# A change to a kernel

A Trainium2 kernel in raw Bass. Each change is traced through the code before it is run; then its result is given, and at the end why.

## The inputs

The reference program's inputs, by name, type and shape:

~~~text
x: float32 [8, 256, 256]
ctx_1024: float32 [8, 256, 256]
mask_BxSxS2_ff1: float32 [8, 256, 256]
mask_BxS2_ff1: float32 [8, 256]
L0_xattn_W_k: float32 [256, 256]
L0_xattn_b_k: float32 [256]
L0_xattn_W_o: float32 [256, 256]
L0_xattn_b_o: float32 [256]
L0_ffn_ln_scale: float32 [256]
L0_ffn_ln_bias: float32 [256]
L0_ffn_gate_w: float32 [8, 256]
L0_ffn_Wg: float32 [8, 256, 512]
L0_ffn_Wu: float32 [8, 256, 512]
L0_ffn_Wd: float32 [8, 512, 256]
L0_ffn_sWg: float32 [256, 512]
L0_ffn_sWu: float32 [256, 512]
L0_ffn_sWd: float32 [512, 256]
~~~

## The kernel

This version passes the check below. Parts that the changes do not touch are left out, as marked.

~~~python
from contextlib import ExitStack
import concourse.bass as bass
from concourse import mybir
from concourse.alu_op_type import AluOpType as ALU
ACT = mybir.ActivationFunctionType
AX = mybir.AxisListType
F32 = mybir.dt.float32
F16 = mybir.dt.float16
BF16 = mybir.dt.bfloat16
I32 = mybir.dt.int32
U32 = mybir.dt.uint32
P = 128
B, S, D = 8, 256, 256
QT = S // P
DC = D // P
T = B * QT
N = B * S
E, TOP_K = 8, 2
I = 512
IC = I // P
CH = D * I // P
ET = N * TOP_K // P + E - 1
ROW = D + 2
LN_EPS = 1e-5
EPS = 1e-5
# ... lines 26 to 33 stand in the diff
        eng.wait_ge(sem, count)
def alone(eng, passed):
    eng.sem_inc(passed, 1)
def xattn_moe_kernel(nc, x, ctx_kd, ctx_dk, cell_mask, seq_mask, wk_t, wo_t, b_o, cols, experts, dispatch, out):
    with ExitStack() as stack:
        def sb(name, shape, dt=F32):
            return stack.enter_context(nc.sbuf_tensor(name, shape, dt))
        def sem(name):
            return stack.enter_context(nc.semaphore(name))
        bank = [stack.enter_context(nc.psum_tensor(f"bank{i}", [P, 512], F32)) for i in range(8)]
# ... lines 44 to 52 left out
        gate_hi = sb("gate_hi", [P, DC, E], F16)
        gate_lo = sb("gate_lo", [P, DC, E], F16)
        ident = sb("ident", [P, P])
        ones_b = sb("ones_b", [P, P], BF16)
        before = sb("before", [P, P], BF16)
        desc = sb("desc", [P, E, T])
        tile_no = sb("tile_no", [1, ET, E], BF16)
        tiny = sb("tiny", [P, 1])
        x1 = sb("x1", [P, T, D])
        rows = sb("rows", [P, T, ROW])
        xt_hi = sb("xt_hi", [P, T, DC, P], F16)
        xt_lo = sb("xt_lo", [P, T, DC, P], F16)
        mv3 = sb("mv3", [P, T, 2])
# ... lines 66 to 73 left out
        xln, x_t, k_t, p, p_t, a_t, xf = [two(slot[i]) for i in range(8, 15)]
# ... lines 75 to 101 left out
        def by_tile(ap):
            return ap.rearrange("p e t -> p t e")
        logit, eq, one1, one2, tmp, expo, cols_incl, offs, zero_first = [et(i) for i in range(9)]
        both = sb("both", [P, E, T], BF16)
        small = sb("small", [P, 12, T])
        ve3, r03, r23, rs3, nm3, m1, mx, m2, z, e2, w1, w2 = [small[:, i, :] for i in range(12)]
        sg_c = sb("sg_c", [P, 2, E])
        n_e = sb("n_e", [P, 4, E])
        n_int = sb("n_int", [P, 2, E], I32)
        posf = sb("posf", [P, T])
        pos = [sb(f"pos{i}", [P, T], U32) for i in range(2)]
        te_cmp = slot[13][0:1, 0:ET * E].rearrange("p (i e) -> p i e", e=E)
        te_f = slot[13][0:1, 320:320 + 2 * ET].rearrange("p (a i) -> p a i", a=2)
        te = sb("te", [1, ET], I32)
# ... lines 116 to 127 left out
        consts_made = sem("consts_made")
# ... lines 129 to 139 left out
        rinv_ready, x1_ready = sem("rinv_ready"), sem("x1_ready")
        stats_ready, mv_ready, ve_ready, ln_ready, r0_ready, nt_ready = (
            sem("stats_ready"), sem("mv_ready"), sem("ve_ready"), sem("ln_ready"), sem("r0_ready"), sem("nt_ready"))
        dve_passed, pool_passed = sem("dve_passed"), sem("pool_passed")
        row_ready, mvx_ready = sem("row_ready"), sem("mvx_ready")
        xf_ready, st3_ready, mv3_ready, txf_done, xhi_ready, xlo_ready, lg_done = (
            sem("xf_ready"), sem("st3_ready"), sem("mv3_ready"), sem("txf_done"), sem("xhi_ready"),
            sem("xlo_ready"), sem("lg_done"))
        whi_ready, wlo_ready = sem("whi_ready"), sem("wlo_ready")
        route = sem("route")
        d_ready, expo_ready, ve3_ready, r03_ready, both_ready, cum_done, pos_ready = (
            sem("d_ready"), sem("expo_ready"), sem("ve3_ready"), sem("r03_ready"), sem("both_ready"),
            sem("cum_done"), sem("pos_ready"))
        w_ready = sem("w_ready")
# ... lines 154 to 168 left out
        def _(sp):
            def load_x(b, q):
                at_least(sp, xln_ready, b - 1)
                at_least(sp, xb_ready, b - 1)
                sp.dma_start(x_in[q], ix(x_v, b)).then_inc(x_loaded[q], 16)
            def load_dk(b, q):
                at_least(sp, k_done, b - 1)
                sp.dma_start(c_dk[q], ix(dk_v, b)).then_inc(dk_loaded[q], 16)
            def load_kd(b, q):
                at_least(sp, a_done, b - 1)
                sp.dma_start(c_kd[q], ix(kd_v, b)).then_inc(kd_loaded[q], 16)
            def load_mask(b, q):
                at_least(sp, logm_ready, b - 1)
                sp.dma_start(cm[q], ix(cm_v, b)).then_inc(cm_loaded[q], 16)
            def load_seq(b):
                at_least(sp, seqm_ready, b)
                sp.dma_start(sm[:, :], seq_mask[bass.ds(b, 1), :].to_broadcast([P, S])).then_inc(sm_loaded, 16)
            def load_chunk(c, q):
                at_least(sp, wlo_ready, c - 1)
                sp.dma_start(stage[q][:, :], experts[bass.ds(c, 1)].rearrange("o p d -> (o p) d")
                             ).then_inc(w_loaded[q], 16)
            load_x(0, 0)
            load_dk(0, 0)
            sp.dma_start(wk[:, :, :], wk_t.rearrange("(c p) q -> p c q", p=P)).then_inc(wk_in, 16)
            load_mask(0, 0)
            load_seq(0)
            sp.dma_start(col[:, :, :], cols).then_inc(cols_in, 16)
            sp.dma_start(bo[:, :], b_o.to_broadcast([P, D])).then_inc(cols_in, 16)
# ... lines 197 to 201 left out
            sp.dma_start(wo[:, :, :], wo_t.rearrange("(c p) o -> p c o", p=P)).then_inc(wo_in, 16)
            load_chunk(1, 1)
            load_kd(1, 1)
            sp.wait_ge(consts_made, 3)
            sp.dma_start(out_v[T], rows[:, T - 1, 0:D]).then_inc(pads_written, 16)
            def pad(b):
                sp.dma_start(disp_v[bass.ds(b * PADS, PADS)].rearrange("i p r -> p i r"),
                             pad_row.rearrange("p (o r) -> p o r", o=1).to_broadcast([P, PADS, ROW])
                             ).then_inc(pads_written, 16)
            def loads(b, q):
                if not isinstance(b, int) or b + 2 < B:
                    load_x(b + 2, q)
# ... lines 214 to 225 stand in the diff
                b = sp.snap(turn * 2 + 2)
                loads(b, 0)
# ... lines 228 to 253 stand in the diff
            load_rows(1, 1)
            for s in (T - 2, T - 1):
                store_shared(s, s % 2)
            load_rows(2, 2)
            load_rows(3, 3)
            with sp.Fori(0, (ET - 3 - 4) // 4) as turn:
                i = sp.snap(turn * 4 + 4)
# ... lines 261 to 265 left out
        def _(pool):
            pool.sem_inc(row_ready, 1)
            pool.memset(tiny[:, :], TINY).then_inc(consts_made, 1)
            pool.memset(pad_row, 0.0).then_inc(tri_zero, 1)
            pool.wait_ge(tri_zero, 1)
            pool.iota(rows[:, T - 1, D + 1:D + 2].bitcast(I32), pattern=[[1, 1]], base=N, channel_multiplier=1
                      ).then_inc(consts_made, 1)
            pool.memset(ident[:, :], 0.0).then_inc(tri_zero, 1)
            pool.wait_ge(tri_zero, 2)
            pool.affine_select(out=ident[:, :], in_=ident[:, :], compare_op=ALU.not_equal, fill=1.0, base=0,
                               pattern=[[-1, P]], channel_multiplier=1).then_inc(consts_made, 1)
# ... lines 277 to 281 left out
            def keep_row(c):
                pool.wait_ge(xf_ready, c + 1)
                pool.tensor_copy(rows[:, bass.ds(c * QT, QT), 0:D], xf).then_inc(row_ready, 1)
            def masks(b, q):
                pool.wait_ge(logm_made, b + 1)
                alone(pool, pool_passed)
                pool.tensor_scalar(cm[q], cm[q], 0.0, MASKED, ALU.is_le, ALU.mult).then_inc(pen_ready, 1)
                pool.wait_ge(seqm_ready, b + 1)
                pool.wait_ge(pen_ready, b + 1)
                pool.tensor_tensor(log_m[:, :, :], log_m[:, :, :], cm[q], ALU.add).then_inc(pen_added, 1)
# ... lines 292 to 297 left out
            pool.memset(ones, 1.0).then_inc(consts_made, 1)
            pool.memset(ones_b[:, :], 1.0).then_inc(consts_made, 1)
            pool.memset(before[:, :], 1.0).then_inc(tri_zero, 1)
            pool.wait_ge(tri_zero, 3)
            pool.affine_select(out=before[:, :], in_=before[:, :], compare_op=ALU.is_gt, fill=0.0, base=0,
                               pattern=[[1, P]], channel_multiplier=-1).then_inc(consts_made, 1)
            residual(1, 1)
            masks(0, 0)
            pool.iota(desc[:, :, :], pattern=[[-1, E], [0, T]], base=E, channel_multiplier=0,
                      allow_small_or_imprecise_dtypes=True).then_inc(consts_made, 1)
            pool.iota(tile_no[:, :, :], pattern=[[1, ET], [0, E]], base=0, channel_multiplier=0,
                      allow_small_or_imprecise_dtypes=True).then_inc(consts_made, 1)
# ... lines 310 to 352 left out
            pool.wait_ge(added, 16 * ET)
        @block.scalar
        def _(act):
            act.preload_act_table_set("natural_log_exp_and_others")
            def split_hi(c, q):
                act.wait_ge(w_loaded[q], 8 * (c - q) + 16)
                act.activation(w_hi[:, bass.ds(c * CH, CH)], stage[q][:, :], ACT.Copy, scale=SW
                               ).then_inc(whi_ready, 1)
            def rough_rstd(n, a, z_):
                act.wait_ge(ve_ready, n)
                act.activation(r0[:, a:z_], ve[:, a:z_], ACT.Ln).then_inc(ln_ready, 1)
                act.wait_ge(ln_ready, n)
                act.activation(r0[:, a:z_], r0[:, a:z_], ACT.Exp, scale=-0.5).then_inc(r0_ready, 1)
# ... lines 366 to 376 left out
            def x_out(b):
                act.wait_ge(tx_done, b + 1)
                act.activation(x_t, two(bank[0][:, :]), ACT.Copy).then_inc(xt_ready, 1)
            def p_out(c):
                act.wait_ge(tp_done, c + 1)
                act.activation(p_t, two(bank[3][:, :]), ACT.Copy).then_inc(pt_ready, 1)
            def a_out(c):
                act.wait_ge(a_done, c + 1)
                act.activation(a_t, two(bank[4][:, :]), ACT.Copy).then_inc(at_ready, 1)
            def xf_hi(c):
                act.wait_ge(txf_done, c + 1)
                act.activation(xt_hi[:, bass.ds(c * QT, QT), :, :],
                               bank[6][:, :].rearrange("p (t c q) -> p t c q", t=QT, c=DC), ACT.Copy, scale=SX
                               ).then_inc(xhi_ready, 1)
            def logs(b, q):
# ... lines 392 to 396 left out
                act.activation(sm_log[:, :], sm[:, :], ACT.Ln, bias=tiny[:, :]).then_inc(logm_made, 1)
            act.wait_ge(consts_made, 3)
            rough_rstd(1, 2, 4)
            act.wait_ge(cols_in, 32)
            def step(b, q):
                reg = not isinstance(b, int)
                if reg or 3 <= b:
                    xf_hi(b - 3)
                if reg or b < B:
                    logs(b, q)
# ... lines 407 to 416 stand in the diff
                    k_out(b)
                if reg or 1 <= b <= B:
# ... lines 419 to 440 stand in the diff
                act.activation(g_act, bank[2 * q][:, :], ACT.Silu, scale=1.0 / (SX * SW)).then_inc(act_ready, 1)
            def h_out(n):
                act.wait_ge(th_done, n + 1)
                at_least(act, d_done, n)
                act.activation(h_hi, bank[4][:, :], ACT.Copy).then_inc(hhi_ready, 1)
            def xe_out(i, q):
                act.wait_ge(tg_done, i + 1)
                act.activation(xe_hi[q], bank[6][:, 0:D].rearrange("p (c t) -> p c t", c=DC), ACT.Copy, scale=SX
                               ).then_inc(ghi_ready, 1)
            def y_out(n, r):
                act.wait_ge(d_done, n + 1)
# ... lines 452 to 474 stand in the diff
                    xe_out(i + 1, (k + 1) % 2)
                silu(i + T, k % 2)
                if y_too:
                    y_out(i + T - 1, (k + 3) % 4)
            expert(0, 0, y_too=False)
# ... lines 480 to 492 left out
        def _(dve):
            def split_lo(c, q):
                dve.wait_ge(whi_ready, c + 1)
                dve.scalar_tensor_tensor(w_lo[:, bass.ds(c * CH, CH)], stage[q][:, :], SW,
                                         w_hi[:, bass.ds(c * CH, CH)], ALU.mult, ALU.subtract
                                         ).then_inc(wlo_ready, 1)
            def seq_penalty(b):
                dve.wait_ge(logm_made, b + 1)
                dve.tensor_scalar(sm[:, :], sm[:, :], 0.0, MASKED, ALU.is_le, ALU.mult).then_inc(smp_ready, 1)
                dve.wait_ge(smp_ready, b + 1)
                dve.tensor_tensor(sm_log[:, :], sm_log[:, :], sm[:, :], ALU.add).then_inc(seqm_ready, 1)
            def add_mask_and_max(c):
# ... lines 505 to 507 left out
                dve.tensor_tensor(p, two(bank[2][:, :]), log_m[:, :, :], ALU.add).then_inc(s_masked, 1)
                dve.wait_ge(s_masked, c + 1)
                dve.tensor_reduce(nmax[:, :], p, AX.X, ALU.max, negate=True).then_inc(max_ready, 1)
            def norms(n, c, q1, b, q, meanwhile=None):
# ... lines 512 to 517 left out
                if c is not None:
                    dve.wait_ge(p_ready, c + 1)
                    dve.reciprocal(rinv[:, :], sums[q1][:, :]).then_inc(rinv_ready, 1)
# ... lines 521 to 528 left out
                    i.then_inc(x1_ready, 1)
# ... lines 530 to 561 left out
            def newton(r, v, t2, res, chain, base):
                dve.tensor_tensor(t2, r, r, ALU.mult).then_inc(chain, 1)
                dve.wait_ge(chain, base + 1)
                dve.scalar_tensor_tensor(t2, t2, -0.5, v, ALU.mult, ALU.mult).then_inc(chain, 1)
                dve.wait_ge(chain, base + 2)
                dve.scalar_tensor_tensor(res, t2, 1.5, r, ALU.add, ALU.mult).then_inc(chain, 1)
                dve.wait_ge(chain, base + 3)
            def xf_stats(c):
                dve.wait_ge(xf_ready, c + 1)
                alone(dve, dve_passed)
                for t in range(QT):
                    i = dve.bn_stats(stats3[:, t, :], xf[:, t, :])
                i.then_inc(st3_ready, 1)
                dve.wait_ge(st3_ready, c + 1)
                alone(dve, dve_passed)
                for t in range(QT):
                    i = dve.bn_aggr(mv_xf[:, t, :], stats3[:, t, :])
                i.then_inc(mvx_ready, 1)
                dve.wait_ge(mvx_ready, c + 1)
                dve.tensor_copy(mv3[:, bass.ds(c * QT, QT), :], mv_xf[:, :, :]).then_inc(mv3_ready, 1)
            def xf_lo(c):
                dve.wait_ge(xhi_ready, c + 1)
                dve.scalar_tensor_tensor(xt_lo[:, bass.ds(c * QT, QT), :, :].rearrange("p t c q -> p (t c q)"),
                                         bank[6][:, :], SX,
                                         xt_hi[:, bass.ds(c * QT, QT), :, :].rearrange("p t c q -> p (t c q)"),
                                         ALU.mult, ALU.subtract).then_inc(xlo_ready, 1)
# ... lines 588 to 594 left out
            dve.tensor_scalar(gate_hi[:, :, :], gate_bias[:, :, 0:E], SG, None, ALU.mult).then_inc(gates_made, 1)
            dve.wait_ge(gates_made, 2)
            dve.scalar_tensor_tensor(gate_lo[:, :, :], gate_bias[:, :, 0:E], SG, gate_hi[:, :, :],
                                     ALU.mult, ALU.subtract).then_inc(gates_made, 1)
            def step(b, q):
                reg = not isinstance(b, int)
                if reg or 1 <= b <= B:
                    add_mask_and_max(b - 1)
                if reg or 3 <= b:
                    xf_lo(b - 3)
                if reg or b < B + 2:
                    def meanwhile():
                        if reg or b < B:
                            seq_penalty(b)
                    norms(b + 2, b - 2 if reg or b >= 2 else None, q, b + 1 if reg or b + 1 < B else None, 1 - q,
                          meanwhile)
# ... lines 611 to 620 stand in the diff
                            ).then_inc(gb_copied, 1)
            step(2, 0)
            with dve.Fori(0, (B - 1 - 3) // 2) as turn:
# ... lines 624 to 703 stand in the diff
                at_least(dve, th_done, n)
                if row is not None:
                    dve.tensor_copy(tok[:, row:row + 1], xg[row][:, D + 1:D + 2].bitcast(U32))
                dve.scalar_tensor_tensor(h, bank[2 * q + 1][:, :], scalar, g_act, ALU.mult, ALU.mult
                                         ).then_inc(h_ready, 1)
            def h_low(n):
                dve.wait_ge(hhi_ready, n + 1)
                dve.tensor_tensor(h_lo, bank[4][:, :], h_hi, ALU.subtract).then_inc(hlo_ready, 1)
            def xe_low(i, q):
                dve.wait_ge(ghi_ready, i + 1)
                dve.scalar_tensor_tensor(xe_lo[q], bank[6][:, 0:D].rearrange("p (c t) -> p c t", c=DC), SX, xe_hi[q],
                                         ALU.mult, ALU.subtract).then_inc(glo_ready, 1)
            def y_shared(s, q):
                dve.wait_ge(d_done, s + 1)
                at_least(dve, shared_stored[q], 8 * (s - q))
# ... lines 719 to 724 stand in the diff
                dve.wait_ge(rows_sent[0], 16 * T)
                dve.tensor_scalar(rows[:, :, D], w2, SH / (SX * SW), None, ALU.mult).then_inc(w_ready, 1)
            def shared(s, q):
# ... lines 728 to 752 stand in the diff
                    xe_low(i + 1, (k + 1) % 2)
                at_least(dve, added, 16 * (i - 3))
                h_mul(i + T, k % 2, xg[k][:, D:D + 1], k)
            expert(0, 0)
            y_shared(T - 1, 1)
# ... lines 758 to 767 left out
        def _(pe):
            pe.wait_ge(consts_made, 3)
            def transposes(dst, src):
                for c in range(2):
                    for t in range(2):
                        i = pe.transpose(dst[:, c, t * P:(t + 1) * P], src[:, t, c * P:(c + 1) * P], ident[:, :])
                return i
            def products(dst, lhs, rhs):
                for m in range(2):
                    for c in range(2):
# ... lines 778 to 807 stand in the diff
                    products(two(bank[1][:, :]), wk, c_dk[q]).then_inc(k_done, 1)
                if s2:
                    pe.wait_ge(p_ready, b)
                    at_least(pe, pt_ready, b - 1)
                    transposes(two(bank[3][:, :]), p).then_inc(tp_done, 1)
                if s1:
                    pe.wait_ge(xln_ready, b + 1)
                    at_least(pe, xt_ready, b)
                    transposes(two(bank[0][:, :]), xln).then_inc(tx_done, 1)
                if s2:
                    pe.wait_ge(pt_ready, b)
                    pe.wait_ge(kd_loaded[1 - q], 8 * (b - 1 - (1 - q)) + 16)
                    at_least(pe, at_ready, b - 1)
                    products(two(bank[4][:, :]), c_kd[1 - q], p_t).then_inc(a_done, 1)
                if s1:
                    pe.wait_ge(xt_ready, b + 1)
                    pe.wait_ge(kt_ready, b + 1)
                    at_least(pe, s_masked, b)
                    products(two(bank[2][:, :]), x_t, k_t).then_inc(s_done, 1)
            pe.wait_ge(wk_in, 16)
            step(0, 0)
            pe.wait_ge(consts_made, 4)
            pe.wait_ge(gates_made, 3)
            for c in range(DC):
                i = pe.matmul(bank[7][:, P:P + 2 * E], ones, gate_bias[:, c, :], start=(c == 0), stop=(c == DC - 1))
            i.then_inc(gb_summed, 1)
            step(1, 1)
            pe.wait_ge(wo_in, 16)
            step(2, 0)
            pe.wait_ge(gb_copied, 1)
            with pe.Fori(0, (B - 1 - 3) // 2) as turn:
# ... lines 839 to 846 stand in the diff
                    for m, (a, part) in enumerate(((a_hi, 0), (a_hi, 1), (a_lo, 0))):
                        i = pe.matmul(dst, a, w[:, part, :], start=(j == 0 and m == 0), stop=(j == n - 1 and m == 2))
                i.then_inc(last, 1)
            def gate_up(n, q, xh, xl, w, between):
                at_least(pe, act_ready, n - 1)
                three(bank[2 * q][:, :], [(xh(c), xl(c), w[:, :, c * I:(c + 1) * I]) for c in range(DC)], g_done)
# ... lines 853 to 856 left out
            def h_trans(n):
                pe.wait_ge(h_ready, n + 1)
                at_least(pe, hlo_ready, n)
                for j in range(IC):
                    i = pe.transpose(bank[4][:, j * P:(j + 1) * P], h[:, j * P:(j + 1) * P], ident[:, :])
                i.then_inc(th_done, 1)
# ... lines 863 to 868 left out
            def down(n, w):
                pe.wait_ge(hlo_ready, n + 1)
                at_least(pe, y_ready, n)
                three(bank[5][:, 0:D],
                      [(h_hi[:, j * P:(j + 1) * P], h_lo[:, j * P:(j + 1) * P],
                        w[:, :, 2 * CH + j * D:2 * CH + (j + 1) * D])
                       for j in range(IC)], d_done)
            w_shared = w_parts[:, :, 0:3 * CH]
            def shared(s, q, between):
                gate_up(s, q,
                        lambda c: xt_hi[:, bass.ds(s, 1), c, :].rearrange("p o q -> p (o q)"),
                        lambda c: xt_lo[:, bass.ds(s, 1), c, :].rearrange("p o q -> p (o q)"), w_shared, between)
            def count_rows():
                pe.wait_ge(both_ready, 1)
                pe.wait_ge(consts_made, 6)
# ... lines 884 to 899 stand in the diff
            shared(T - 1, 1, last_between)
            down(T - 2, w_shared)
            pe.wait_ge(pos_ready, 1)
            pe.wait_ge(wlo_ready, 3 * (E + 1))
            def weights(i):
                off = pe.value_load(te[0:1, bass.ds(i, 1)], min_val=3 * CH, max_val=3 * E * CH)
# ... lines 906 to 929 left out
def kernel(**inputs):
# ... lines 931 to 939 left out
    gate, up, down = (_np.concatenate([f[pre + "s" + n][None], f[pre + n]]) for n in ("Wg", "Wu", "Wd"))
# ... lines 941 to 964 left out
~~~

## The check

Each version is built for the chip and then run in the instruction-level simulator with its race detector on. The run must end, and the outputs must be finite and agree with the reference within bounds. A version can fail by a data race, a semaphore race, a deadlock, NaN or inf, wrong values, a read of memory that it has not written, or a refusal by the build. The simulator fills memory that was never written with NaN and refuses most reads of bytes that still belong to an earlier tile.

## Change 1, to the kernel above

~~~diff
--- before.py
+++ after.py
@@ -26,8 +26,9 @@
 TINY = 2.0 ** -64
 MASKED = -1e30
 SX, SW, SG, SH = 2.0 ** 8, 2.0 ** 6, 2.0 ** 8, 4.0
-CHUNKS_A = 9
-FIRST_CHUNKS = 2
+CHUNKS_A = 8
+FIRST_CHUNKS = 3
+ROUTED = 7
 PADS = -(-ET // B)
 def at_least(eng, sem, count):
     if not (isinstance(count, int) and count <= 0):
@@ -214,12 +215,13 @@
                 if not isinstance(b, int) or 1 <= b < B - 1:
                     load_dk(b + 1, 1 - q)
                     load_mask(b + 1, 1 - q)
-                load_chunk(b + FIRST_CHUNKS, q)
+                load_chunk(b + FIRST_CHUNKS, 1 - q)
                 if not isinstance(b, int) or b + 1 < B:
                     load_seq(b + 1)
                 if not isinstance(b, int) or 1 <= b < B - 1:
                     load_kd(b + 1, 1 - q)
                 pad(b)
+            load_chunk(2, 0)
             loads(0, 0)
             loads(1, 1)
             with sp.Fori(0, (B - 2 - 2) // 2) as turn:
@@ -228,26 +230,25 @@
                 loads(b + 1, 1)
             loads(B - 2, 0)
             loads(B - 1, 1)
-            load_chunk(B + FIRST_CHUNKS, B % 2)
             def store_shared(s, q):
                 sp.wait_ge(y_ready, s + 1)
                 sp.dma_start(ix(out_v, s), y[q]).then_inc(shared_stored[q], 16)
             c0 = FIRST_CHUNKS + CHUNKS_A
-            load_chunk(c0, c0 % 2)
             load_chunk(c0 + 1, (c0 + 1) % 2)
-            load_chunk(c0 + 2, c0 % 2)
-            store_shared(0, 0)
-            with sp.Fori(0, (T - 3 - 1) // 2) as turn:
-                s = sp.snap(turn * 2 + 1)
-                load_chunk(s + c0 + 2, (c0 + 1) % 2)
-                store_shared(s, 1)
-                load_chunk(s + c0 + 3, c0 % 2)
-                store_shared(s + 1, 0)
-            load_chunk(T - 3 + c0 + 2, (c0 + 1) % 2)
+            for s in range(ROUTED - 1):
+                store_shared(s, s % 2)
+            def store_and_load(s, q, c):
+                store_shared(s - 1, 1 - q)
+                load_chunk(c, c0 % 2)
+                load_chunk(c + 1, (c0 + 1) % 2)
+            with sp.Fori(0, (T - 3 - ROUTED) // 2) as turn:
+                for k in range(2):
+                    store_and_load(sp.snap(turn * 2 + ROUTED + k), (ROUTED + k) % 2, sp.snap(turn * 4 + 2 * k + c0 + 2))
+            store_and_load(T - 3, (T - 3) % 2, 3 * (E + 1) - 2)
+            store_shared(T - 3, (T - 3) % 2)
             def load_rows(i, q):
                 at_least(sp, h_ready, i + T - 3)
                 sp.dma_start(xg[q], ix(disp_v, i)).then_inc(xg_loaded[q], 16)
-            store_shared(T - 3, (T - 3) % 2)
             for i in range(2):
                 sp.wait_ge(rows_sent[i], 16 * T)
             load_rows(0, 0)
@@ -407,10 +408,12 @@
                 if reg or 1 <= b <= B:
                     exps(b - 1, 1 - q)
                 if reg or 1 <= b <= CHUNKS_A:
-                    split_hi(b + FIRST_CHUNKS - 1, 1 - q)
+                    split_hi(b + FIRST_CHUNKS - 1, q)
+                if not reg and b == B:
+                    p_out(b - 1)
                 if reg or b < B + 2:
                     rough_rstd(b + 2, 0 if reg or b >= 2 else 2, 4 if reg or b + 1 < B else 2)
-                if reg or 1 <= b <= B:
+                if reg or 1 <= b < B:
                     p_out(b - 1)
                 if reg or b < B:
                     x_out(b)
@@ -419,22 +422,15 @@
                     a_out(b - 1)
             step(0, 0)
             for c in range(FIRST_CHUNKS):
-                split_hi(c, c)
+                split_hi(c, c % 2)
             step(1, 1)
             step(2, 0)
             with act.Fori(0, (B - 1 - 3) // 2) as turn:
                 b = act.snap(turn * 2 + 3)
                 step(b, 1)
                 step(b + 1, 0)
-            for b in range(B - 1, B + 3):
-                step(b, b % 2)
-            act.wait_ge(ve3_ready, 1)
-            act.activation(r03, ve3, ACT.Ln).then_inc(ln_ready, 1)
-            act.wait_ge(ln_ready, B + 4)
-            act.activation(r03, r03, ACT.Exp, scale=-0.5).then_inc(r03_ready, 1)
-            act.wait_ge(d_ready, 1)
-            act.activation(expo, tmp, ACT.Exp).then_inc(expo_ready, 1)
-            act.preload_act_table(ACT.Silu)
+            step(B - 1, (B - 1) % 2)
+            step(B, B % 2)
             def silu(n, q):
                 act.wait_ge(g_done, n + 1)
                 at_least(act, h_ready, n)
@@ -452,23 +448,39 @@
                 at_least(act, added, 16 * (n - T - 3))
                 act.activation(y[r], bank[5][:, 0:D], ACT.Copy, scale=1.0 / (SH * SW)
                                ).then_inc(y_ready, 1)
+            act.preload_act_table(ACT.Silu)
+            silu(0, 0)
+            xf_hi(B - 2)
+            h_out(0)
+            silu(1, 1)
+            act.preload_act_table_set("natural_log_exp_and_others")
+            rough_rstd(B + 3, 0, 2)
+            xf_hi(B - 1)
+            act.wait_ge(ve3_ready, 1)
+            act.activation(r03, ve3, ACT.Ln).then_inc(ln_ready, 1)
+            act.wait_ge(ln_ready, B + 4)
+            act.activation(r03, r03, ACT.Exp, scale=-0.5).then_inc(r03_ready, 1)
+            act.preload_act_table(ACT.Silu)
+            for s in range(2, ROUTED):
+                h_out(s - 1)
+                silu(s, s % 2)
+                if s == ROUTED - 3:
+                    act.preload_act_table_set("natural_log_exp_and_others")
+                    act.wait_ge(d_ready, 1)
+                    act.activation(expo, tmp, ACT.Exp).then_inc(expo_ready, 1)
+                    act.preload_act_table(ACT.Silu)
             c0 = FIRST_CHUNKS + CHUNKS_A
-            silu(0, 0)
-            split_hi(c0, c0 % 2)
-            def shared(s, q):
-                h_out(s - 1)
-                silu(s, q)
-                split_hi(s + c0, (c0 + q) % 2)
-            shared(1, 1)
-            shared(2, 0)
-            with act.Fori(0, (T - 1 - 3) // 2) as turn:
-                s = act.snap(turn * 2 + 3)
-                shared(s, 1)
-                shared(s + 1, 0)
+            with act.Fori(0, (T - 1 - ROUTED) // 2) as turn:
+                for k in range(2):
+                    s = act.snap(turn * 2 + ROUTED + k)
+                    c = act.snap(turn * 4 + 2 * k + c0)
+                    h_out(s - 1)
+                    silu(s, (ROUTED + k) % 2)
+                    split_hi(c, c0 % 2)
+                    split_hi(c + 1, (c0 + 1) % 2)
             h_out(T - 2)
             xe_out(0, 0)
             silu(T - 1, 1)
-            split_hi(T - 1 + c0, (c0 + T - 1) % 2)
             def expert(i, k, more=True, y_too=True):
                 h_out(i + T - 1)
                 if more:
@@ -611,10 +623,10 @@
                 if reg or 2 <= b < B + 2:
                     xf_stats(b - 2)
                 if reg or 1 <= b <= CHUNKS_A:
-                    split_lo(b + FIRST_CHUNKS - 1, 1 - q)
+                    split_lo(b + FIRST_CHUNKS - 1, q)
             step(0, 0)
             for c in range(FIRST_CHUNKS):
-                split_lo(c, c)
+                split_lo(c, c % 2)
             step(1, 1)
             dve.wait_ge(gb_summed, 1)
             dve.tensor_copy(sg_c[:, :, :], bank[7][:, P:P + 2 * E].rearrange("p (a e) -> p a e", a=2)
@@ -624,80 +636,8 @@
                 b = dve.snap(turn * 2 + 3)
                 step(b, 1)
                 step(b + 1, 0)
-            for b in range(B - 1, B + 3):
-                step(b, b % 2)
-            count = [0]
-            def then(i):
-                i.then_inc(route, 1)
-                count[0] += 1
-                dve.wait_ge(route, count[0])
-            def over_experts(ap):
-                return ap.rearrange("p (o t) -> p o t", o=1).to_broadcast([P, E, T])
-            def over_tiles(ap):
-                return ap.rearrange("p (e o) -> p e o", o=1).to_broadcast([P, E, T])
-            dve.wait_ge(mv3_ready, B)
-            dve.tensor_scalar(ve3, mv3[:, :, 1], LN_EPS, None, ALU.add).then_inc(ve3_ready, 1)
-            dve.wait_ge(ve3_ready, 1)
-            dve.wait_ge(r03_ready, 1)
-            newton(r03, ve3, r23, rs3, route, count[0])
-            count[0] += 3
-            dve.scalar_tensor_tensor(nm3, mv3[:, :, 0], -1.0, rs3, ALU.mult, ALU.mult)
-            then(dve.tensor_scalar(r23, rs3, 1.0 / (SX * SG), None, ALU.mult))
-            dve.wait_ge(lg_done, B)
-            dve.tensor_tensor(logit, bank[7][:, 0:P].rearrange("p (t e) -> p e t", e=E), over_experts(r23), ALU.mult)
-            then(dve.tensor_tensor(tmp, over_tiles(sg_c[:, 0, :]), over_experts(nm3), ALU.mult))
-            then(dve.tensor_tensor(logit, logit, tmp, ALU.add))
-            then(dve.tensor_tensor(logit, logit, over_tiles(sg_c[:, 1, :]), ALU.add))
-            then(dve.tensor_reduce(m1, by_tile(logit), AX.X, ALU.max))
-            dve.tensor_tensor(tmp, logit, over_experts(m1), ALU.subtract).then_inc(d_ready, 1)
-            then(dve.tensor_tensor(eq, logit, over_experts(m1), ALU.is_equal))
-            dve.wait_ge(consts_made, 8)
-            then(dve.tensor_tensor(eq, eq, desc[:, :, :], ALU.mult))
-            then(dve.tensor_reduce(mx, by_tile(eq), AX.X, ALU.max))
-            then(dve.tensor_tensor(one1, desc[:, :, :], over_experts(mx), ALU.is_equal))
-            then(dve.scalar_tensor_tensor(logit, one1, -1e30, logit, ALU.mult, ALU.add))
-            then(dve.tensor_reduce(m2, by_tile(logit), AX.X, ALU.max))
-            then(dve.tensor_tensor(eq, logit, over_experts(m2), ALU.is_equal))
-            then(dve.tensor_tensor(eq, eq, desc[:, :, :], ALU.mult))
-            then(dve.tensor_reduce(mx, by_tile(eq), AX.X, ALU.max))
-            then(dve.tensor_tensor(one2, desc[:, :, :], over_experts(mx), ALU.is_equal))
-            dve.tensor_tensor(both[:, :, :], one1, one2, ALU.add).then_inc(both_ready, 1)
-            dve.wait_ge(expo_ready, 1)
-            then(dve.tensor_reduce(z, by_tile(expo), AX.X, ALU.add))
-            then(dve.tensor_tensor(tmp, expo, one2, ALU.mult))
-            then(dve.tensor_reduce(e2, by_tile(tmp), AX.X, ALU.add))
-            then(dve.scalar_tensor_tensor(z, z, EPS, e2, ALU.mult, ALU.add))
-            then(dve.tensor_scalar(z, z, 1.0, None, ALU.add))
-            then(dve.reciprocal(w1, z))
-            then(dve.tensor_tensor(w2, w1, e2, ALU.mult))
-            dve.wait_ge(row_ready, B + 1)
-            dve.tensor_scalar(rows[:, :, D], w1, SH / (SX * SW), None, ALU.mult).then_inc(w_ready, 1)
-            then(dve.memset(zero_first, 1.0))
-            dve.wait_ge(cum_done, 1)
-            then(dve.tensor_copy(tmp, bank[7][:, 2 * P:3 * P].rearrange("p (e t) -> p e t", e=E)))
-            then(dve.memset(zero_first[:, :, 0:1], 0.0))
-            flat = lambda ap: ap.rearrange("p e t -> p (e t)")
-            then(dve.tensor_tensor_scan(flat(cols_incl), flat(zero_first), flat(tmp), 0.0, ALU.mult, ALU.add))
-            then(dve.tensor_tensor(offs, cols_incl, tmp, ALU.subtract))
-            then(dve.tensor_scalar(n_int[:, 0, :], cols_incl[:, :, T - 1], float(P - 1), None, ALU.add))
-            then(dve.tensor_scalar(n_int[:, 1, :], n_int[:, 0, :], 7, None, ALU.logical_shift_right))
-            dve.memset(n_e[:, 2, :], 1.0)
-            then(dve.tensor_copy(n_e[:, 0, :], n_int[:, 1, :]))
-            then(dve.tensor_tensor_scan(n_e[:, 1, :], n_e[:, 2, :], n_e[:, 0, :], 0.0, ALU.mult, ALU.add))
-            then(dve.tensor_tensor(n_e[:, 3, :], n_e[:, 1, :], n_e[:, 0, :], ALU.subtract))
-            then(dve.tensor_scalar(n_e[:, 3, :], n_e[:, 3, :], float(P), None, ALU.mult))
-            then(dve.tensor_tensor(offs, offs, over_tiles(n_e[:, 3, :]), ALU.add))
-            then(dve.tensor_tensor(offs, offs, bank[7][:, 3 * P:4 * P].rearrange("p (e t) -> p e t", e=E), ALU.add))
-            for k, one in enumerate((one1, one2)):
-                then(dve.tensor_tensor(tmp, offs, one, ALU.mult))
-                then(dve.tensor_reduce(posf[:, :], by_tile(tmp), AX.X, ALU.add))
-                i = dve.tensor_copy(pos[k][:, :], posf[:, :])
-                then(i)
-            then(dve.tensor_tensor(te_cmp[:, :, :], tile_no[:, :, :],
-                                   n_e[0:1, 1, :].rearrange("p (o e) -> p o e", o=1).to_broadcast([1, ET, E]), ALU.is_ge))
-            then(dve.tensor_reduce(te_f[:, 0, :], te_cmp[:, :, :], AX.X, ALU.add))
-            then(dve.tensor_scalar(te_f[:, 1, :], te_f[:, 0, :], float(E - 1), 3.0 * CH, ALU.min, ALU.mult))
-            dve.tensor_scalar(te[:, :], te_f[:, 1, :], 3.0 * CH, None, ALU.add).then_inc(pos_ready, 1)
+            step(B - 1, (B - 1) % 2)
+            step(B, B % 2)
             def h_mul(n, q, scalar, row=None):
                 dve.wait_ge(u_done, n + 1)
                 dve.wait_ge(act_ready, n + 1)
@@ -719,6 +659,86 @@
                 dve.scalar_tensor_tensor(y[q], bank[5][:, 0:D], 1.0 / (SH * SW),
                                          x1[:, bass.ds(s, 1), :].rearrange("p o d -> p (o d)"), ALU.mult, ALU.add
                                          ).then_inc(y_ready, 1)
+            count = [0]
+            def then(i):
+                i.then_inc(route, 1)
+                count[0] += 1
+                dve.wait_ge(route, count[0])
+            def over_experts(ap):
+                return ap.rearrange("p (o t) -> p o t", o=1).to_broadcast([P, E, T])
+            def over_tiles(ap):
+                return ap.rearrange("p (e o) -> p e o", o=1).to_broadcast([P, E, T])
+            def flat(ap):
+                return ap.rearrange("p e t -> p (e t)")
+            def third_norm():
+                dve.wait_ge(mv3_ready, B)
+                dve.tensor_scalar(ve3, mv3[:, :, 1], LN_EPS, None, ALU.add).then_inc(ve3_ready, 1)
+            def logits():
+                dve.wait_ge(ve3_ready, 1)
+                dve.wait_ge(r03_ready, 1)
+                newton(r03, ve3, r23, rs3, route, count[0])
+                count[0] += 3
+                dve.scalar_tensor_tensor(nm3, mv3[:, :, 0], -1.0, rs3, ALU.mult, ALU.mult)
+                then(dve.tensor_scalar(r23, rs3, 1.0 / (SX * SG), None, ALU.mult))
+                dve.wait_ge(lg_done, B)
+                dve.tensor_tensor(logit, bank[7][:, 0:P].rearrange("p (t e) -> p e t", e=E), over_experts(r23), ALU.mult)
+                then(dve.tensor_tensor(tmp, over_tiles(sg_c[:, 0, :]), over_experts(nm3), ALU.mult))
+                then(dve.tensor_tensor(logit, logit, tmp, ALU.add))
+                then(dve.tensor_tensor(logit, logit, over_tiles(sg_c[:, 1, :]), ALU.add))
+                then(dve.tensor_reduce(m1, by_tile(logit), AX.X, ALU.max))
+            def choices():
+                dve.tensor_tensor(tmp, logit, over_experts(m1), ALU.subtract).then_inc(d_ready, 1)
+                then(dve.tensor_tensor(eq, logit, over_experts(m1), ALU.is_equal))
+                dve.wait_ge(consts_made, 8)
+                then(dve.tensor_tensor(eq, eq, desc[:, :, :], ALU.mult))
+                then(dve.tensor_reduce(mx, by_tile(eq), AX.X, ALU.max))
+                then(dve.tensor_tensor(one1, desc[:, :, :], over_experts(mx), ALU.is_equal))
+                then(dve.scalar_tensor_tensor(logit, one1, -1e30, logit, ALU.mult, ALU.add))
+                then(dve.tensor_reduce(m2, by_tile(logit), AX.X, ALU.max))
+                then(dve.tensor_tensor(eq, logit, over_experts(m2), ALU.is_equal))
+                then(dve.tensor_tensor(eq, eq, desc[:, :, :], ALU.mult))
+                then(dve.tensor_reduce(mx, by_tile(eq), AX.X, ALU.max))
+                then(dve.tensor_tensor(one2, desc[:, :, :], over_experts(mx), ALU.is_equal))
+                dve.tensor_tensor(both[:, :, :], one1, one2, ALU.add).then_inc(both_ready, 1)
+            def places():
+                dve.wait_ge(expo_ready, 1)
+                then(dve.memset(zero_first, 1.0))
+                dve.wait_ge(cum_done, 1)
+                then(dve.tensor_copy(tmp, bank[7][:, 2 * P:3 * P].rearrange("p (e t) -> p e t", e=E)))
+                then(dve.memset(zero_first[:, :, 0:1], 0.0))
+                then(dve.tensor_tensor_scan(flat(cols_incl), flat(zero_first), flat(tmp), 0.0, ALU.mult, ALU.add))
+                then(dve.tensor_tensor(offs, cols_incl, tmp, ALU.subtract))
+                then(dve.tensor_scalar(n_int[:, 0, :], cols_incl[:, :, T - 1], float(P - 1), None, ALU.add))
+                then(dve.tensor_scalar(n_int[:, 1, :], n_int[:, 0, :], 7, None, ALU.logical_shift_right))
+                dve.memset(n_e[:, 2, :], 1.0)
+                then(dve.tensor_copy(n_e[:, 0, :], n_int[:, 1, :]))
+                then(dve.tensor_tensor_scan(n_e[:, 1, :], n_e[:, 2, :], n_e[:, 0, :], 0.0, ALU.mult, ALU.add))
+                then(dve.tensor_tensor(n_e[:, 3, :], n_e[:, 1, :], n_e[:, 0, :], ALU.subtract))
+                then(dve.tensor_scalar(n_e[:, 3, :], n_e[:, 3, :], float(P), None, ALU.mult))
+            def positions():
+                then(dve.tensor_tensor(offs, offs, over_tiles(n_e[:, 3, :]), ALU.add))
+                then(dve.tensor_tensor(offs, offs, bank[7][:, 3 * P:4 * P].rearrange("p (e t) -> p e t", e=E), ALU.add))
+                for k, one in enumerate((one1, one2)):
+                    then(dve.tensor_tensor(tmp, offs, one, ALU.mult))
+                    then(dve.tensor_reduce(posf[:, :], by_tile(tmp), AX.X, ALU.add))
+                    i = dve.tensor_copy(pos[k][:, :], posf[:, :])
+                    then(i)
+            def weights_and_tiles():
+                then(dve.tensor_tensor(te_cmp[:, :, :], tile_no[:, :, :],
+                                       n_e[0:1, 1, :].rearrange("p (o e) -> p o e", o=1).to_broadcast([1, ET, E]), ALU.is_ge))
+                then(dve.tensor_reduce(te_f[:, 0, :], te_cmp[:, :, :], AX.X, ALU.add))
+                then(dve.tensor_scalar(te_f[:, 1, :], te_f[:, 0, :], float(E - 1), 3.0 * CH, ALU.min, ALU.mult))
+                dve.tensor_scalar(te[:, :], te_f[:, 1, :], 3.0 * CH, None, ALU.add).then_inc(pos_ready, 1)
+                dve.wait_ge(expo_ready, 1)
+                then(dve.tensor_reduce(z, by_tile(expo), AX.X, ALU.add))
+                then(dve.tensor_tensor(tmp, expo, one2, ALU.mult))
+                then(dve.tensor_reduce(e2, by_tile(tmp), AX.X, ALU.add))
+                then(dve.scalar_tensor_tensor(z, z, EPS, e2, ALU.mult, ALU.add))
+                then(dve.tensor_scalar(z, z, 1.0, None, ALU.add))
+                then(dve.reciprocal(w1, z))
+                then(dve.tensor_tensor(w2, w1, e2, ALU.mult))
+                dve.wait_ge(row_ready, B + 1)
+                dve.tensor_scalar(rows[:, :, D], w1, SH / (SX * SW), None, ALU.mult).then_inc(w_ready, 1)
             shared_scale = SH / (SX * SW)
             c0 = FIRST_CHUNKS + CHUNKS_A
             def second_weights():
@@ -728,25 +748,39 @@
                 h_low(s - 1)
                 h_mul(s, q, shared_scale)
                 y_shared(s - 1, 1 - q)
-                split_lo(s + c0, (c0 + q) % 2)
+            def shared_and_split(first, count):
+                with dve.Fori(0, count // 2) as turn:
+                    for k in range(2):
+                        s = dve.snap(turn * 2 + first + k)
+                        c = dve.snap(turn * 4 + 2 * (k + first - ROUTED) + c0)
+                        shared(s, (first + k) % 2)
+                        split_lo(c, c0 % 2)
+                        split_lo(c + 1, (c0 + 1) % 2)
             h_mul(0, 0, shared_scale)
-            split_lo(c0, c0 % 2)
-            shared(1, 1)
+            xf_lo(B - 2)
+            norms(B + 3, B - 1, (B - 1) % 2, None, None, lambda: h_low(0))
+            xf_stats(B - 1)
+            third_norm()
+            h_mul(1, 1, shared_scale)
+            y_shared(0, 0)
+            xf_lo(B - 1)
             shared(2, 0)
-            with dve.Fori(0, (9 - 3) // 2) as turn:
-                s = dve.snap(turn * 2 + 3)
-                shared(s, 1)
-                shared(s + 1, 0)
+            logits()
+            shared(3, 1)
+            choices()
+            shared(4, 0)
+            places()
+            shared(5, 1)
+            positions()
+            shared(6, 0)
+            weights_and_tiles()
+            shared_and_split(ROUTED, 4)
             second_weights()
-            with dve.Fori(0, (T - 1 - 9) // 2) as turn:
-                s = dve.snap(turn * 2 + 9)
-                shared(s, 1)
-                shared(s + 1, 0)
+            shared_and_split(ROUTED + 4, 4)
             h_low(T - 2)
             xe_low(0, 0)
             h_mul(T - 1, 1, shared_scale)
             y_shared(T - 2, 0)
-            split_lo(T - 1 + c0, (c0 + T - 1) % 2)
             def expert(i, k, more=True):
                 h_low(i + T - 1)
                 if more:
@@ -778,30 +812,34 @@
                         i = pe.matmul(dst[:, m, :], lhs[:, c, m * P:(m + 1) * P], rhs[:, c, :],
                                       start=(c == 0), stop=(c == 1))
                 return i
+            def xf_trans(c):
+                pe.wait_ge(xf_ready, c + 1)
+                for t in range(QT):
+                    for m in range(DC):
+                        i = pe.transpose(bank[6][:, (t * DC + m) * P:(t * DC + m + 1) * P],
+                                         xf[:, t, m * P:(m + 1) * P], ident[:, :])
+                i.then_inc(txf_done, 1)
+            def gate_products(c):
+                pe.wait_ge(xlo_ready, c + 1)
+                for t in range(QT):
+                    pair = [(xt_hi, gate_hi), (xt_hi, gate_lo), (xt_lo, gate_hi)]
+                    for m in range(DC):
+                        for j, (a, g) in enumerate(pair):
+                            i = pe.matmul(bank[7][:, bass.ds((c * QT + t) * E, E)],
+                                          a[:, bass.ds(c * QT + t, 1), m, :].rearrange("p o q -> p (o q)"),
+                                          g[:, m, :], start=(m == 0 and j == 0), stop=(m == DC - 1 and j == 2))
+                i.then_inc(lg_done, 1)
             def step(b, q):
                 reg = not isinstance(b, int)
                 s1, s2, s3, s4 = reg or b < B, reg or 1 <= b <= B, reg or 2 <= b <= B + 1, reg or 3 <= b
                 if s4:
-                    pe.wait_ge(xf_ready, b - 2)
-                    for t in range(QT):
-                        for c in range(DC):
-                            i = pe.transpose(bank[6][:, (t * DC + c) * P:(t * DC + c + 1) * P],
-                                             xf[:, t, c * P:(c + 1) * P], ident[:, :])
-                    i.then_inc(txf_done, 1)
+                    xf_trans(b - 3)
                 if s3:
                     pe.wait_ge(at_ready, b - 1)
                     at_least(pe, x1_ready, b - 2)
                     products(two(bank[5][:, :]), a_t, wo).then_inc(o_done, 1)
                 if s4:
-                    pe.wait_ge(xlo_ready, b - 2)
-                    for t in range(QT):
-                        pair = [(xt_hi, gate_hi), (xt_hi, gate_lo), (xt_lo, gate_hi)]
-                        for c in range(DC):
-                            for j, (a, g) in enumerate(pair):
-                                i = pe.matmul(bank[7][:, bass.ds((b * QT - 3 * QT + t) * E, E)],
-                                              a[:, bass.ds(b * QT - 3 * QT + t, 1), c, :].rearrange("p o q -> p (o q)"),
-                                              g[:, c, :], start=(c == 0 and j == 0), stop=(c == DC - 1 and j == 2))
-                    i.then_inc(lg_done, 1)
+                    gate_products(b - 3)
                 if s1:
                     pe.wait_ge(dk_loaded[q], 8 * (b - q) + 16)
                     at_least(pe, kt_ready, b)
@@ -839,8 +877,8 @@
                 b = pe.snap(turn * 2 + 3)
                 step(b, 1)
                 step(b + 1, 0)
-            for b in range(B - 1, B + 3):
-                step(b, b % 2)
+            step(B - 1, (B - 1) % 2)
+            step(B, B % 2)
             def three(dst, pairs, last):
                 n = len(pairs)
                 for j, (a_hi, a_lo, w) in enumerate(pairs):
@@ -884,16 +922,27 @@
                 flat = both[:, :, :].rearrange("p e t -> p (e t)")
                 pe.matmul(bank[7][:, 2 * P:3 * P], ones_b[:, :], flat, start=True, stop=True)
                 pe.matmul(bank[7][:, 3 * P:4 * P], before[:, :], flat, start=True, stop=True).then_inc(cum_done, 1)
+            def shared_and_down(s, q):
+                shared(s, q, lambda: h_trans(s - 1))
+                down(s - 1, w_shared)
             pe.wait_ge(wlo_ready, 3)
-            shared(0, 0, count_rows)
-            for s in range(1, 3):
-                shared(s, s % 2, lambda: h_trans(s - 1))
-                down(s - 1, w_shared)
-            with pe.Fori(0, (T - 1 - 3) // 2) as turn:
-                s = pe.snap(turn * 2 + 3)
+            shared(0, 0, lambda: None)
+            step(B + 1, (B + 1) % 2)
+            pe.wait_ge(x1_ready, B)
+            shared_and_down(1, 1)
+            xf_trans(B - 1)
+            shared(2, 0, lambda: h_trans(1))
+            gate_products(B - 1)
+            down(1, w_shared)
+            shared_and_down(3, 1)
+            shared_and_down(4, 0)
+            count_rows()
+            for s in range(5, ROUTED):
+                shared_and_down(s, s % 2)
+            with pe.Fori(0, (T - 1 - ROUTED) // 2) as turn:
+                s = pe.snap(turn * 2 + ROUTED)
                 for k in range(2):
-                    shared(s + k, (1 + k) % 2, lambda: h_trans(s + k - 1))
-                    down(s + k - 1, w_shared)
+                    shared_and_down(s + k, (ROUTED + k) % 2)
             def last_between():
                 h_trans(T - 2)
                 rows_trans(0, 0)
~~~

### Trace

1. The hunks in order.
 - Constants: `CHUNKS_A` 9 to 8, `FIRST_CHUNKS` 2 to 3, new `ROUTED = 7`.
 - SP `loads`: chunk `b + FIRST_CHUNKS` now goes into stage `1 - q`; `load_chunk(2, 0)` is added before `loads(0, 0)`.
 - SP tail: `load_chunk(B + FIRST_CHUNKS, ...)`, `load_chunk(c0, ...)` and `load_chunk(c0 + 2, ...)` are removed and `load_chunk(c0 + 1, ...)` stays. The stores of `y` are regrouped and two chunks are loaded per `store_and_load`. Touched: `stage`, `w_loaded`, `wlo_ready`, `y_ready`, `shared_stored`.
 - ACT `step`: stage parity of `split_hi`, and `p_out(B - 1)` earlier. Steps 9 and 10 are replaced by explicit calls woven with `silu` and `h_out`. `split_hi` runs twice per token tile from tile 7.
 - DVE: the same parity change. The routing block is cut into `third_norm`, `logits`, `choices`, `places`, `positions` and `weights_and_tiles`, woven into tiles 0 to 6. `split_lo` runs twice per tile from tile 7.
 - PE: `xf_trans` and `gate_products` are split out. Step 9 and the pieces of step 10 run among the shared tiles, and `count_rows` moves after tile 4. Banks 0 to 7 are touched.

2. Derived numbers. B = 8 and T = 16. E = 8 gives 3 * (E + 1) = 27 chunks, numbered 0 to 26. The new `c0` is 3 + 8 = 11, and the old one was 2 + 9 = 11. Chunks 11 to 26 are 16 chunks, and tiles 7 to 14 are 8 tiles at two chunks each, so the consumers' tail count fits.

3. ACT consumers. `for c in range(FIRST_CHUNKS)` with `split_hi(c, c % 2)` takes 0, 1, 2. `step(b, q)` for b = 1..8 takes `b + 2`, that is 3..10, in stage q. b = 1 gives chunk 3 in stage 1, and b = 8 gives chunk 10 in stage 0. The Fori then has (15 - 7) // 2 = 4 turns with `c = turn * 4 + 2 * k + c0`: first 11, 12, then 13, 14, and at the last trip 25, 26. All 27 chunks are consumed, odd ones in stage 1.

4. DVE consumers. Initially 0, 1, 2, then 3..10. In `shared_and_split(7, 4)` c starts at 2 * (7 - 7) + 11 = 11 and reaches 17, with `c + 1` = 18. In `shared_and_split(11, 4)` it starts at 2 * 4 + 11 = 19 and reaches 25, 26. This agrees with ACT, and parity is consistent.

5. SP producers. Chunk 1 is visible, and chunk 0 is in lines 197 to 201, left out (the passing version loads 2 next, from `loads(0, 0)`). New: `load_chunk(2, 0)`. `loads` runs for b = 0, 1, four Fori trips 2..5, then 6 and 7. It loads 3..10: b = 0 uses stage 1, b = 7 has q = 1 and uses stage 0 for chunk 10. The tail then issues `load_chunk(c0 + 1, (c0 + 1) % 2)`, which is chunk 12 in stage 0.
 `store_and_load` in the Fori of (16 - 3 - 7) // 2 = 3 turns gets `turn * 4 + 2 * k + c0 + 2`: 13/14, 15/16, then 17..20, then 21..24. The last call has 3 * 9 - 2 = 25 and loads 25/26.
 The list is 0..10, 12, 13..26. Does any line load chunk 11?

6. Test of that question. In the passing version `loads` covered 2..9, `load_chunk(B + FIRST_CHUNKS, ...)` was 10, and `load_chunk(c0, c0 % 2)` was 11. With `FIRST_CHUNKS = 3`, the expression `B + FIRST_CHUNKS` would itself be 11, but that line is removed, and so is `load_chunk(c0, c0 % 2)`. The retained line is the one with `c0 + 1`. No printed line after `loads(B - 1, 1)` names 11, and `loads` cannot reach it because b stops at 7. The left-out SP lines 197 to 201 precede this code and are unchanged; the passing version's counts of 8 * (c - q) + 16 leave no room for an extra stage-1 load there.

7. Consequence in semaphore values. Stage 1 receives chunks 1, 3, 5, 7, 9, five DMAs of 16, so `w_loaded[1]` reaches 80. At tile 7 ACT executes `split_hi(11, 1)`, whose wait is 8 * (11 - 1) + 16 = 96. The next stage-1 load is chunk 13, guarded by `at_least(sp, wlo_ready, c - 1)` = 12. Eleven splits (0..10) have been done, so `wlo_ready` is 11. The twelfth is `split_lo(11, 1)`, which waits `whi_ready` >= 12, incremented only by the `split_hi(11, 1)` that is stuck. The cycle is SP on DVE, DVE on ACT, ACT on SP. The load of chunk 12 waits `wlo_ready` >= 11 and goes through, but it increments only `w_loaded[0]`.

8. Can something fail before tile 7? The weaving is followed first. PE `shared(0, 0)` writes banks 0 and 1, whose readers finished because PE step 7 waited `xt_ready` and `kt_ready` at 8. In `step(9)`, `xf_trans(6)` lets ACT do `xf_hi(6)` after `silu(0)`, then DVE does `xf_lo(6)` after `h_mul(0, 0, ...)`. Nothing there waits on a later PE item. Banks 2, 3 and 4 were drained by the `p_ready`, `pt_ready` and `at_ready` waits at 8. Bank 5 is protected by `pe.wait_ge(x1_ready, B)`.

9. `norms(B + 3, ..., lambda: h_low(0))` needs `hhi_ready` 1. ACT `h_out(0)` needs `th_done` 1, and PE issues that inside tile 1 after `x1_ready` 8. Where `meanwhile` is called lies in lines 530 to 561, left out. In the printed skeleton `x1_ready` comes in the earlier part of `norms`, while `rough_rstd(B + 3, 0, 2)` waits `ve_ready` and stands behind `silu(1, 1)`, which needs `g_done` 2, and PE gives that after `x1_ready` 8 without DVE's norm result. No cycle is visible.

10. Second xf tile: `xf_trans(7)` rewrites bank 6 after `gate_products(6)` waited `xlo_ready` 7, so the DVE read is over. Whether the new `h`, `g_act` and `y` share slots with live `xf` or `a_t` is in lines 66 to 101, left out, so no finding rests on it.

11. Routing: `logits` waits `lg_done` 8, given by `gate_products(7)` in tile 2. `choices` writes `tmp` and increments `d_ready`; ACT waits `d_ready` 1 after `silu(4)` and writes `expo`; `places` waits `expo_ready` before rewriting `tmp`. PE `count_rows` follows tile 4 and waits `both_ready`, and `cum_done` then releases `places`, which DVE reaches after `shared(4, 0)`. The bank 7 reads in `logits` precede `both_ready`. These close.

12. Weighing. Certain on every schedule: chunk 11 is never loaded, and ACT, DVE and SP stop at tile 7, with `w_loaded[1]` at 80 against 96. Only possible: an overlap among slots that are not printed, which would report a race earlier. Stale data in stage 1 is not read, because the wait itself blocks. The forecast is a deadlock.

Verdict before the run: it deadlocks (chance of passing: 2 in 100).

### Result

The version deadlocked.

~~~text
DeadlockException: Deadlock detected!
simulate(): machine quiescent with 5 timeline(s) still parked — deadlock:
  Core 0: SP waits for DVE, DVE waits for ACT, ACT waits for SP.
  The program has branches, so an instruction said to be still to come may never run.
  Core 0: SP is stuck at I-4868 (FusedRegOps, just before kernel.py:189): wlo_ready (Sem170) is 11 and must be >= 12. DVE I-1977 (TensorScalarPtr, kernel.py:508) would add 1, but comes 2 instructions after I-4930, where DVE is stuck; 7 more instructions would add to it.
  Core 0: DVE is stuck at I-4930 (FusedRegOps, just before kernel.py:508): whi_ready (Sem169) is 11 and must be >= 12. ACT I-1007 (Activation, kernel.py:360) would add 1, but comes 1 instruction after I-4901, where ACT is stuck; 3 more instructions would add to it.
  Core 0: ACT is stuck at I-4901 (FusedRegOps, just before kernel.py:360): w_loaded1 (Sem113) is 80 and must be >= 96. SP I-236 (DMACopy, kernel.py:189) would add 16, but comes 1 instruction after I-4868, where SP is stuck; 2 more instructions would add to it.
  Core 0: PL is stuck at I-553 (RegisterMove, just before kernel.py:337): w_ready (Sem179) is 1 and must be >= 2. DVE I-2050 (TensorScalarPtr, kernel.py:746) would add 1, but comes 21 instructions after I-4930, where DVE is stuck.
  Core 0: PE is stuck at I-3112 (EventSemaphore, just before kernel.py:886): hlo_ready (Sem186) is 7 and must be >= 8. DVE I-1942 (TensorTensor, kernel.py:651) adds 1 on each pass of its loop, and DVE is stuck in that loop at I-4930; 16 more instructions would add to it.
~~~

## Trying a fix

Step 7 found it: `w_loaded1` is 80 against 96 because no line loads chunk 11, which leaves `whi_ready` and `wlo_ready` at 11 against 12. The change removed `load_chunk(c0, c0 % 2)`. The repair restores that load before chunk 12; PL and PE are downstream of DVE.

~~~diff
--- before.py
+++ after.py
@@ -235,4 +235,5 @@
                 sp.dma_start(ix(out_v, s), y[q]).then_inc(shared_stored[q], 16)
             c0 = FIRST_CHUNKS + CHUNKS_A
+            load_chunk(c0, c0 % 2)
             load_chunk(c0 + 1, (c0 + 1) % 2)
             for s in range(ROUTED - 1):
~~~

Chunk 11 goes out at `wlo_ready` 10, after chunk 9 left stage 1, and brings `w_loaded[1]` to 96. Tile 7 then releases chunks 13 and 14, and each later pair follows the same way up to 25 and 26. The routing before tile 7 already ran without a reported race. The remaining risk is a fault after tile 7, in the expert phase or in slots that are not printed. Chance of passing: 88 in 100.

The patched version passed the check.

The run confirms that the missing load of chunk 11 was the fault, and that tiles 7 to 15 and the experts pass the check too; the patched version was not run on a chip. The patch cures the fault: the load supplies the data that both splits read. It gives up no part of the change, and the wait inside the restored load, for `wlo_ready` 10, is weaker than the wait for 11 of the load that follows it. No other printed line needs mending.

## Why change 1 failed

The rule is the code's own: the count in `w_loaded[q]` that `split_hi` waits for before chunk c is met only when stage q has had as many loads as it has chunks up to c. Before the change, `load_chunk(B + FIRST_CHUNKS, B % 2)` and `load_chunk(c0, c0 % 2)` joined the chunks of `loads` to the tail. A chip would hang as well, by the Trainium skill's page "Debugging Trainium Hangs", which names unsatisfiable semaphore waits as a cause (not run).

The trace in hindsight. The forecast was right, and steps 5 to 7 decided it.

Step 5 is false in "four Fori trips 2..5": (8 - 2 - 2) // 2 is 2 trips with two `loads` calls each, so four values of b; the chunk list is unaffected.

Step 10 is false in calling all of lines 66 to 101 left out: line 74 is printed, and it puts `a_t` in `slot[13]` and `xf` in `slot[14]`. Where `h`, `g_act` and `y` lie is still not printed, so its doubt stood.

Step 5 places chunk 0's load in left-out lines, and step 9 guessed the order inside `norms` from a skeleton. The first run reaching tile 7 and the patched version passing settle that doubt, and step 10's doubt about slots, for the checker. The patched version has no second fault that the check finds.

To carry over. When a change shifts the constants of a chunked load and deletes loads around a loop, list every chunk index the producer issues and every index the consumers wait for, and compare the two lists one by one.
